# A change to a kernel

A Trainium2 kernel in Tile. Each change is traced through the code before it is run; then its result is given, and at the end why.

## The inputs

From the reference program:

~~~python
kernel_name = 'mk_gnn_preln_d1_gnn_r16_0e191d'
~~~

The reference program's inputs, by name, type and shape:

~~~text
x: float32 [3125, 768]
src: int32 [53125]
dst: int32 [53125]
L0_gnn_W1: float32 [768, 1024]
L0_gnn_a_src1: float32 [4, 256]
L0_gnn_a_dst1: float32 [4, 256]
L0_gnn_b1: float32 [1024]
L0_gnn_g1: float32 [1024]
L0_gnn_be1: float32 [1024]
L0_gnn_Wr1: float32 [768, 1024]
L0_gnn_br1: float32 [1024]
L0_gnn_W2: float32 [1024, 768]
L0_gnn_a_src2: float32 [1, 768]
L0_gnn_a_dst2: float32 [1, 768]
L0_gnn_b2: float32 [768]
L0_gnn_g2: float32 [768]
L0_gnn_be2: float32 [768]
L0_gnn_Wr2: float32 [1024, 768]
L0_gnn_br2: float32 [768]
~~~

## The kernel

This version passes the check below. Parts that the changes do not touch are left out, as marked.

~~~python
from contextlib import ExitStack
from itertools import count
import concourse.bass as bass
import concourse.tile as tile
from concourse import mybir
from concourse.bass import ds
from concourse.masks import make_identity
from concourse._compat import with_exitstack
F32 = mybir.dt.float32
F32R = mybir.dt.float32r
BF16 = mybir.dt.bfloat16
F8 = mybir.dt.float8e4
# ... lines 13 to 27 left out
S = J * 128
# ... lines 29 to 32 left out
WIN = 640
# ... lines 34 to 61 left out
):
# ... lines 63 to 71 left out
    Q = 125
# ... lines 73 to 87 left out
    NQ = 4 * NB
    W = WIN + 64
# ... lines 90 to 98 left out
    dram = ctx.enter_context(tc.tile_pool(name="dram", bufs=1, space=DRAM))
# ... lines 100 to 111 left out
    hot_d = dram.tile([NB, 128, WIN], F8, name="hot_d")
# ... lines 113 to 148 left out
        return bass.AP(tensor=vec.tensor, offset=vec.offset, ap=[[0, parts], [1, n]])
# ... lines 150 to 191 left out
    def divided(pool, v, shape, name, by=P):
# ... lines 193 to 206 left out
    def edge_list(ep, pe):
# ... lines 208 to 234 left out
        nc.gpsimd.dma_start(views_d, bass.AP(tensor=pk_d.tensor, offset=pk_d.offset, ap=[[32, EV], [1, W]]))
        yield
        cnt = ep.tile([Q, NQ + 3], F32, name="cnt")
# ... lines 238 to 244 left out
        for i in range(2):
            less = ep.tile([Q, F], BF16, name="less", bufs=2)
            nc.vector.tensor_scalar(less, d_f[:, :F], mark[:, 3 + i:4 + i], 0.0, op0=OP.is_lt, op1=OP.add,
                                    accum_out=below[:, i:i + 1])
        NT = NQ + 1
        nc.vector.tensor_scalar(cnt[:, :NT], iota_f[:Q, :NT], mark[:, 2:3], float(F), op0=OP.is_ge, op1=OP.mult)
        part = ep.tile([Q, NT], F32, name="part")
        for i in range(2):
            nc.vector.tensor_scalar(part, iota_f[:Q, :NT], mark[:, i:i + 1], below[:, i:i + 1],
                                    op0=OP.is_equal, op1=OP.mult)
            nc.vector.tensor_add(cnt[:, :NT], cnt[:, :NT], part)
        yield
        nc.vector.tensor_reduce(cnt[:, NT:NT + 1], own, axis=AX.X, op=OP.add)
        down = ep.tile([Q, F], F32, name="down")
        nc.vector.tensor_tensor(down, d_f[:, :F], d_f[:, 1:], OP.is_gt)
        nc.vector.tensor_reduce(cnt[:, NT + 1:], down, axis=AX.X, op=OP.add)
        nc.vector.tensor_tensor(below[:, 0:1], d_f[:, F - 1:F], mark[:, 5:6], OP.is_ge)
        nc.vector.scalar_tensor_tensor(cnt[:, NT + 1:], below[:, 0:1], 2.0, cnt[:, NT + 1:], op0=OP.mult, op1=OP.add)
# ... lines 263 to 265 left out
        nc.tensor.matmul(p_c[:1, :NQ + 3], ones, cnt, start=True, stop=True)
# ... lines 267 to 311 left out
    def windows(pe):
        with tc.tile_pool(name="cw", bufs=1, side="right", reuse_waits="tile") as ep:
# ... lines 314 to 354 left out
            v = w[:, :WIN]
            nc.vector.tensor_scalar(a[:, :WIN], v, 0.0, back[:n], op0=OP.is_gt, op1=OP.mult)
            nc.vector.tensor_add(v, v, a[:, :WIN])
            nc.sync.dma_start(tails[1:], w[:n - 1, 512:WIN])
            yield
            nc.vector.scalar_tensor_tensor(w[:, :P], tails, later[:n], w[:, :P], op0=OP.mult, op1=OP.add)
            r16 = ep.tile([n, 3, WIN], I16, name="r16")
            nc.vector.tensor_scalar(m[:, :WIN], v, CODE - 1, None, op0=OP.bitwise_and)
            nc.vector.tensor_scalar(m[:, :WIN], m[:, :WIN], 1.0, 0.0, op0=OP.subtract, op1=OP.max)
            nc.vector.tensor_scalar(r16[:, 1], m[:, :WIN], float(N - 1), None, op0=OP.min)
            nc.vector.tensor_scalar(r16[:, 2], r16[:, 1], P - 1, None, op0=OP.bitwise_and)
            nc.vector.tensor_scalar(a[:, :WIN], v, CODE.bit_length() - 1, None, op0=OP.logical_shift_right)
            nc.vector.scalar_tensor_tensor(m[:, :WIN], v, 0.0, a[:, :WIN], op0=OP.is_gt, op1=OP.add)
            nc.vector.tensor_scalar(r16[:, 0], m[:, :WIN], 1.0, None, op0=OP.subtract)
            for i, d in enumerate((rel16_d, src16_d, slo16_d)):
                for q in range(4):
                    e = WIN if q == 3 else 512
                    nc.sync.dma_start(d.rearrange("(b f) -> b f", f=S)[:, 512 * q:512 * q + e], r16[q::4, i, :e])
        with tc.tile_pool(name="wn", bufs=1, side="right", reuse_waits="tile") as ep:
# ... lines 374 to 420 left out
    def fold(abs_, w, nk, heads, cols, to):
        for h in range(heads):
            cs = slice(h * cols, (h + 1) * cols)
            for k in range(nk):
                for m in range(2):
                    nc.vector.scalar_tensor_tensor(abs_[2 + m][:, cs], w[:, k, cs], 1.0, abs_[m][:, cs],
                                                   op0=OP.mult, op1=OP.mult,
                                                   accum_out=to[:, k, m * heads + h:m * heads + h + 1])
# ... lines 429 to 454 left out
    def window(pool, b):
        t = pool.tile([128, WIN], I16, name="near", bufs=3)
        for q in range(4):
            o = b * S + 512 * q
            nc.sync.dma_start(t[32 * q:32 * q + 32], rel16_d[o:o + WIN][None, :].to_broadcast([32, WIN]))
        return t
    def one_hot(pool, list_, n, name, bufs=3):
# ... lines 462 to 468 left out
    def own_products(heads, pp, oh, tabd_b, bufs=1):
        n = 6 * heads
        pd = pp.tile([128, 512], F32, name="pd", bufs=bufs)[:, :J * n]
        for c in range(WIN // 128):
# ... lines 473 to 495 left out
    def rows_and_slots(heads, pp, tag, bufs):
        R, G = heads * NB, group_of(heads)
        def to_rows(t, xs):
            for j0 in range(0, J, 4):
# ... lines 500 to 504 left out
                nc.scalar.activation(xs[:, j0 * 128:(j0 + n) * 128], pq[:R, :n * 128], AF.Copy)
# ... lines 506 to 553 left out
    def totals(heads, al, alo, alo_d, keep, xs, pp, tag, bufs):
# ... lines 555 to 560 left out
        for i, _ in enumerate(to_slots(xs, lambda js, p: nc.scalar.activation(alo[:, js, heads:, :], p, AF.Copy))):
# ... lines 562 to 666 left out
    with tc.tile_pool(name="m1", bufs=1) as mp:
# ... lines 668 to 674 left out
        with tc.tile_pool(name="h0", bufs=1) as hp, tc.tile_pool(name="pm1", bufs=1, space=PSUM) as pm1, \
# ... lines 676 to 681 left out
            so = right.enter_context(tc.tile_pool(name="so1", bufs=1, side="right"))
            own = so.tile([128, J, 2 * H, NB], F32, name="own")
            tabs = so.tile([P, 3, H, NB], BF16, name="tabs")
            cnt = so.tile([128, NB], F32, name="cnt")
            with tc.tile_pool(name="w1", bufs=1) as wp, tc.tile_pool(name="d1", bufs=2) as dp, \
                    tc.tile_pool(name="pd1", bufs=1, space=PSUM) as pp, \
# ... lines 688 to 716 left out
                        h0[b] = later_in[i][:, :, o:o + r]
                    else:
                        i = soon.index(b)
                        if i % GB == 0:
                            groups.append(hp.tile([128, NK1, GB * P], F32, name=f"h0g{i // GB}"))
                        h0[b] = groups[-1][:, :, i % GB * P:i % GB * P + P]
                    xt = ring[:r, b % AHEAD]
                    for k0 in range(0, NK1, 3):
                        pt = pp.tile([128, 4, 128], F32, name="pt", bufs=3)
                        for k in range(3):
                            nc.tensor.transpose(pt[:, k, :r], xt[:, (k0 + k) * 128:(k0 + k + 1) * 128],
                                                ident[:r, :r])
                        nc.scalar.activation(h0[b][:, k0:k0 + 3, :], pt[:, :3, :r], AF.Relu)
                    if b + AHEAD < NB:
                        fetch(b + AHEAD)
                    for i in range(NG):
                        if b == late_in[i][-1]:
                            nc.sync.dma_start(h0T_d[i][:, :, :cols_of(i)], later_in[i])
                C = W1C // 3
                rows1 = {}
                known = 0
                saved = [9, 17, 23, NB]
                def product(b, i):
                    nonlocal known
                    r = rows_of(b)
                    if i == 0:
                        rows1[b] = wp.tile([P, 2 * C], F32, name="row", bufs=3)[:r]
                    row = wp.tile([P, HC - 2 * C], F32, name="rowa", bufs=3)[:r] if i == 2 else rows1[b]
                    o = 0 if i == 2 else i * C
                    pm = pm1.tile([128, 512], F32, name="pm", bufs=3)
                    for k in range(NK1):
                        nc.tensor.matmul(pm[:r, :C], h0[b][:, k, :], w1[:, k, i * C:(i + 1) * C],
                                         start=(k == 0), stop=(k == NK1 - 1))
                        if k == NK1 - 1:
                            e = min((i + 1) * C, HC) - i * C
                            nc.scalar.activation(row[:, o:o + e], pm[:r, :e], AF.Copy)
                            if e < C:
                                nc.scalar.activation(asad1[:r, b, :], pm[:r, e:C], AF.Copy)
                                known = b + 1
                                store_rows(nc.sync, table1[:, 2 * C:], b, row)
                                if known in saved:
                                    g0 = ([0] + saved)[saved.index(known)]
                                    nc.sync.dma_start(
                                        as1_d.rearrange("(b p) v -> p b v", p=128)[:, g0:known, :],
                                        asad1[:, g0:known, :H])
                            elif i == 1:
                                store_rows(nc.sync, table1[:, :2 * C], b, rows1.pop(b))
                        if k % 3 == 2:
                            yield
                ahead_of = [(0, 0), (1, 0), (0, 1), (2, 0), (1, 1), (2, 1)]
                rest = [(b, i) for b in range(3, NB) for i in range(2)]
                turns = {1: ahead_of[:2], 2: ahead_of[2:4], 3: ahead_of[4:], 4: [(0, 2), (1, 2)],
                         5: [(2, 2), (3, 2)], 6: [(4, 2), (5, 2)]}
                for b in range(7, NB + 1):
                    turns[b] = [(b - 1, 2)]
                    if 9 <= b < 14:
                        turns[b].append(rest.pop(0))
                def products(todo):
                    for b, i in todo:
                        yield from product(b, i)
                def fold_w2():
                    with tc.tile_pool(name="wf", bufs=2, side="right", reuse_waits="tile") as fp:
                        ab2 = fp.tile([128, 2, C2], F32, name="ab2", bufs=1)
                        for i, a in enumerate((a_src2, a_dst2)):
                            nc.sync.dma_start(ab2[:, i, :], bcast(a, C2, 128))
                        w2k = {}
                        def get(k):
                            if k < NK2:
                                w2k[k] = fp.tile([128, C2], F32, name="w2k")
                                nc.sync.dma_start(w2k[k], W2[k * 128:(k + 1) * 128, :])
                        get(0)
                        get(1)
                        yield
                        for k in range(NK2):
                            for i in range(2):
                                t = fp.tile([128, C2], F32, name="w2t", bufs=1)
                                nc.vector.scalar_tensor_tensor(t, w2k[k], 1.0, ab2[:, i, :], op0=OP.mult, op1=OP.mult,
                                                               accum_out=wa2[:, k, i:i + 1])
                            get(k + 2)
                            if k % 2:
# ... lines 797 to 803 stand in the diff
                        yield
                        def table(b0, b1):
                            n = b1 - b0
                            part = parts_of(sb, asad1[:, b0:b1].rearrange("p b v -> p (b v)"), n * 2 * H, "own%d" % b0)
                            t = sb.tile([P, n, 4, 3, 2 * H], BF16, name="tabd%d" % b0)
                            v = lambda i: part[:, i, :].rearrange("p (b v) -> p b v", v=2 * H)
                            by_quarter(t, v, n, H)
                            for i in range(3):
                                nc.vector.tensor_copy(tabs[:, i, :, b0:b1], v(i)[:, :, :H].rearrange("p b h -> p h b"))
                            for b in range(b0, b1):
                                tabd[b] = t[:, b - b0]
                        cuts = [0, 6, 12, 17, 20, 22, 23, 24, NB]
                        upto = dict(zip(cuts[:-1], cuts[1:]))
# ... lines 817 to 826 stand in the diff
                                table(b, upto[b])
                            if b:
                                own_values(own, b - 1, own_products(H, pp, ohs.pop(b - 1), tabd[b - 1]))
                            yield
                def beside():
                    with tc.tile_pool(name="fa", bufs=1, side="right", reuse_waits="tile") as ap:
                        abs1 = folded(ap, H, C1, a_src1, a_dst1, nc.sync)
                        yield
                        yield from fold(abs1, w1, NK1, H, C1, w1[:, :, HC:])
                    with tc.tile_pool(name="el", bufs=1, side="right", reuse_waits="tile") as ep:
                        yield from edge_list(ep, pp)
                    lists = windows(pp)
                    next(lists)
                    for _ in range(9):
                        yield
                    for _ in lists:
                        yield
                    yield from fold_w2()
                    yield from own_lookups()
                work = beside()
                quota = {-2: 1, -1: 0, 0: 1, 1: 2, 2: 2, 3: 3, 4: 3, 5: 3, 6: 3, 7: 3}
                for b in range(2):
                    fetch(b)
                for b in range(-2, NB + 1):
                    if b == -2:
                        nc.vector.memset(w1[:, :, 0:HC:C], 0.0)
                        for i in range(3):
                            cs = slice(i * C, min((i + 1) * C, HC))
                            for k in range(NK1):
                                nc.gpsimd.dma_start(w1[:, k, cs], W1[k * 128:(k + 1) * 128, cs])
                    if b + 2 < NB and b > 3:
                        stats(b + 2)
                    if b == -1:
                        for i in range(2, AHEAD):
                            fetch(i)
                    if 0 <= b + 1 < NB:
                        normal(b + 1)
                    if 0 <= b < NB:
                        flip(b)
                    if b <= 3:
                        stats(b + 2)
                    todo = products(turns.get(b, ()))
                    for i in range(3):
                        for _ in range(2 if b < 7 else 1 if i < 2 else 9):
                            next(todo, None)
                        if i < quota.get(b, 1 if b < 14 else 2):
                            next(work, None)
                    for _ in todo:
                        pass
                wr1 = mp.tile([128, NK1, HC], F32, tag="B", name="wr1")
                for k in range(NK1):
                    nc.sync.dma_start(wr1[:, k, :], Wr1[k * 128:(k + 1) * 128, :])
                def early():
                    for gi in range(EARLY):
                        for m in range(NK2):
                            if m % 2 == 0:
                                rt = hp.tile([128, GB, 2, P], F32, name="rt", bufs=2)
                            pm = pm1.tile([128, 512], F32, name="pm", bufs=3)
                            for k in range(NK1):
                                nc.tensor.matmul(pm, wr1[:, k, m * 128:(m + 1) * 128], groups[gi][:, k, :],
                                                 start=(k == 0), stop=(k == NK1 - 1))
                                if k == NK1 - 1:
                                    nc.scalar.activation(rt[:, :, m % 2, :], pm.rearrange("p (b n) -> p b n", n=P),
                                                         AF.Identity, bias=br1_c[:, m:m + 1])
                                    if m % 2:
                                        for i in range(GB):
                                            nc.sync.dma_start(r1T_d[soon[gi * GB + i]][:, m - 1:m + 1, :], rt[:, i])
                                yield
                def alphas():
                    ready = []
                    for b in gathered:
                        got = so.tile([128, J, H], F32, name="got", bufs=3)
                        for j in range(J):
                            nc.gpsimd.indirect_dma_start(
                                out=got[:, POS[j], :], out_offset=None, in_=as1_d[:, :],
                                in_offset=bass.IndirectOffsetOnAxis(ap=idx_s[:, b * J + j:b * J + j + 1], axis=0))
                        ready.append((got, b))
                        if len(ready) > 1:
                            t, o = ready.pop(0)
                            nc.gpsimd.tensor_copy(al1[:, :, :, o], t)
# ... lines 907 to 926 left out
            with tc.tile_pool(name="pq1", bufs=1, space=PSUM) as pp:
                with tc.tile_pool(name="sb1", bufs=1) as sb:
                    n = J * H * NB
                    pick = scr[:, :n].rearrange("p (j h b) -> p j h b", h=H, b=NB)
                    def ends_of_lists():
                        of_i = sb.tile([128, 128], I32, name="of_i")
                        nc.vector.tensor_scalar(of_i, iota_i, 5, None, op0=OP.logical_shift_right)
                        of_f = sb.tile([128, 128], F32, name="of_f")
                        nc.vector.tensor_copy(of_f, of_i)
                        tri = sb.tile([128, 128], F32, name="tri")
                        nc.vector.tensor_scalar(tri, iota_f, node_f, None, op0=OP.is_ge)
                        yield
                        same = sb.tile([128, 128], F32, name="same")
                        nc.vector.tensor_scalar(same, of_f, quarter_f, None, op0=OP.is_equal)
                        nc.vector.tensor_tensor(tri, tri, same, OP.mult)
                        spot = sb.tile([4, 128], F32, name="spot")
                        nc.vector.tensor_scalar(spot, of_f[:4], node_f[:4], None, op0=OP.is_equal)
                        mine_f = sb.tile([128, 4], F32, name="mine_f")
# ... lines 945 to 947 left out
                        nc.tensor.matmul(held_p[:NB, :4], cnt, mine_f, start=True, stop=True)
                        held = sb.tile([NB, 4], F32, name="held")
                        nc.vector.tensor_copy(held, held_p[:NB, :4])
                        yield
                        begin = sb.tile([NB, 4], F32, name="begin")
# ... lines 953 to 960 left out
                        turned = sb.tile([4, NB], F32, name="turned")
                        nc.vector.tensor_copy(turned, begin_p[:4, :NB])
                        yield
                        nc.vector.tensor_scalar(has[:, 0], cnt, 0.5, None, op0=OP.is_gt)
# ... lines 965 to 967 left out
                        nc.tensor.matmul(upto_p[:, :NB], tri, cnt, start=True, stop=False)
                        nc.tensor.matmul(upto_p[:, :NB], spot, turned, start=False, stop=True)
                        upto = sb.tile([128, NB], F32, name="upto")
                        nc.vector.tensor_copy(upto, upto_p[:, :NB])
                        yield
                        yield from last_slots(sb, upto)
# ... lines 974 to 977 left out
                    for n, b in enumerate(looked):
                        for _ in range((n + 1) * 112 // len(looked) - n * 112 // len(looked)):
                            next(fill, None)
                        t = sb.tile([128, S], I16, name="s", bufs=2)
                        nc.sync.dma_start(t, slo16_d[b * S:(b + 1) * S][None, :].to_broadcast([128, S]))
                        ohs = one_hot(sb, t, S, "ohs")
                        ohh = sb.tile([128, J, NB], BF16, name="ohh", bufs=3)
# ... lines 985 to 987 left out
                        source_values(H, al1, b, pp, 4, group_of(H), ohs, tabs, ohh, pick)
# ... lines 989 to 991 left out
                    none = sb.tile([128, NB * J], F32, name="none")
                    nc.vector.tensor_scalar(none, rel_s, 0.0, float(CODE), op0=OP.is_lt, op1=OP.mult)
                    nc.vector.tensor_tensor(idx_k, none, idx_s, OP.add)
                with tc.tile_pool(name="sr1", bufs=1) as sr:
# ... lines 996 to 998 left out
        with tc.tile_pool(name="w2", bufs=1, reuse_waits="tile") as wp, tc.tile_pool(name="e1", bufs=2, reuse_waits="tile") as ep, \
                tc.tile_pool(name="a1", bufs=1, reuse_waits="tile") as ap, \
                tc.tile_pool(name="g1", bufs=1, reuse_waits="tile") as gp, tc.tile_pool(name="pg1", bufs=1, space=PSUM) as pp:
# ... lines 1002 to 1047 left out
            def end1(b, z, share):
# ... lines 1049 to 1092 left out
                for i, (pm, (o, n)) in enumerate(zip(pms, halves)):
                    m = min(n, C2 + 1 - o)
                    nc.scalar.activation(row[:, o:o + m], pm[half_at(b, i), :m], AF.Copy)
# ... lines 1096 to 1099 left out
    with tc.tile_pool(name="m2", bufs=1, reuse_waits="tile") as mp, \
            tc.tile_pool(name="pg2", bufs=1, space=PSUM, reuse_waits="tile") as pp:
# ... lines 1102 to 1104 left out
        def small(shape, name, dt=F32, bufs=1):
# ... lines 1106 to 1117 left out
        def load_hot(b):
            if b < NB:
                hots[b] = small([128, WIN], "hot", F8, 3)
                nc.sync.dma_start(hots[b], hot_d[b])
        pens[0] = small([128, WIN], "pen")
        xrs = {0: small([128, C2], "xr", bufs=5)}
        load_hot(0)
        e0 = small([P, WIN], "e")
        w0 = small([128, WIN], "w", bufs=2)
# ... lines 1127 to 1190 left out
        def values(b, k):
            for j in ROUNDS[k]:
                if (b, j) in gs:
                    nc.scalar.activation(slots[b % 2][:, POS[j], :], gs[b, j][:, C2:C2 + 1].to_broadcast([128, 32]), AF.Copy)
        def penalty(b):
            if b < NB:
                pen = pens[b] = pens.get(b) or small([128, WIN], "pen")
# ... lines 1198 to 1201 left out
        def softmax(b):
# ... lines 1203 to 1205 left out
            for c in range(WIN // 128):
# ... lines 1207 to 1209 left out
            e, e0 = e0 or small([P, WIN], "e"), None
            nc.vector.tensor_tensor_reduce(out=e, in0=mix[:, :WIN], in1=pen, scale=1.0, scalar=-BIG,
                                           op0=OP.add, op1=OP.max, accum_out=top)
# ... lines 1213 to 1216 left out
            nc.scalar.activation(e, e, AF.Exp, bias=top, accum_out=v[:, 0:1])
# ... lines 1218 to 1220 left out
            for c in range(WIN // 128):
                nc.tensor.transpose(mix[:, c * 128:(c + 1) * 128], e[:, c * 128:(c + 1) * 128], ident)
            yield
            w, w0 = w0 or small([128, WIN], "w", bufs=2), None
            nc.vector.tensor_copy(w[:, :512], mix[:, :512])
            nc.scalar.activation(w[:, 512:], mix[:, 512:WIN], AF.Copy)
# ... lines 1227 to 1325 left out
):
# ... lines 1327 to 1346 left out
    dram = ctx.enter_context(tc.tile_pool(name="dram", bufs=1, space=DRAM))
# ... lines 1348 to 1371 left out
        return bass.AP(tensor=vec.tensor, offset=vec.offset, ap=[[0, parts], [1, n]])
    def rows(t, b):
        return t[b * P:(b + 1) * P, :]
    def edges_prologue():
        with tc.tile_pool(name="ep", bufs=1) as ep, tc.tile_pool(name="epp", bufs=1, space=PSUM) as epp:
# ... lines 1377 to 1493 left out
    def dense(pool, psum, b, zT, nk, w, wa, wr, br_b, heads, cols, R, table, res_d):
# ... lines 1495 to 1508 left out
        for i in range(2):
# ... lines 1510 to 1513 left out
            nc.scalar.activation(row[:, i * f:(i + 1) * f], pm[:, :f], AF.Copy)
# ... lines 1515 to 1524 left out
    def attend(heads, cols, R, table):
# ... lines 1526 to 1532 left out
        with tc.tile_pool(name="gp", bufs=1) as gp, tc.tile_pool(name="lw", bufs=2) as lw, \
                tc.tile_pool(name="lp", bufs=1, space=PSUM) as lp:
# ... lines 1535 to 1548 left out
            def weigh(pipe, iv, loaded):
# ... lines 1550 to 1562 left out
                nc.scalar.activation(ohT, po[:, :TB, :P], AF.Copy)
# ... lines 1564 to 1599 left out
                for j in range(TB):
                    for h in range(heads):
                        c = g[:, j, h * cols:(h + 1) * cols]
                        nc.scalar.activation(c, c, AF.Copy, scale=ex[:, j, h:h + 1])
# ... lines 1604 to 1627 left out
    with tc.tile_pool(name="w1", bufs=1) as wp, tc.tile_pool(name="d1", bufs=2) as dp:
# ... lines 1629 to 1633 left out
        with tc.tile_pool(name="wr1", bufs=1) as wrp, tc.tile_pool(name="pd1", bufs=1, space=PSUM) as pp:
# ... lines 1635 to 1652 left out
    with tc.tile_pool(name="wr2", bufs=1) as wp, tc.tile_pool(name="d2", bufs=2) as dp, \
            tc.tile_pool(name="pd2", bufs=1, space=PSUM) as pp:
# ... lines 1655 to 1666 left out
        for b in range(NB):
# ... lines 1668 to 1680 left out
            hT = transposed(dp, pp, z, NK2, AF.Copy)
            dense(dp, pp, b, hT, NK2, w2, wa2, wr2, vecs["br2"], 1, C2, R2, table2, res2_d)
    attend(1, C2, R2, table2)
    with tc.tile_pool(name="v3", bufs=1) as wp, tc.tile_pool(name="d3", bufs=3) as dp:
# ... lines 1685 to 1721 left out
    for i, (shape, dtype) in enumerate(_OUTS):
# ... lines 1723 to 1729 left out
~~~

## The check

Each version is built for the chip and then run in the instruction-level simulator with its race detector on. The run must end, and the outputs must be finite and agree with the reference within bounds. A version can fail by a data race, a semaphore race, a deadlock, NaN or inf, wrong values, a read of memory that it has not written, or a refusal by the build. The simulator fills memory that was never written with NaN and refuses most reads of bytes that still belong to an earlier tile. Tile gives a tile its slot at its first write; tiles of one tag take their slots in the order in which the code first writes them, while other ready work may be reordered; a deadlock over slots is found when the kernel is built.

## Change 1, to the kernel above

~~~diff
--- before.py
+++ after.py
@@ -797,7 +797,6 @@
                                 yield
                 def own_lookups():
                     with tc.tile_pool(name="sd1", bufs=1, side="right", reuse_waits="tile") as sb:
-                        junk = sb.tile([128, WIN], BF16, name="junk")
                         ohs, tabd = {}, {}
                         ds_ = {b: window(sb, b) for b in range(3)}
                         yield
@@ -817,10 +816,11 @@
                         for b in range(NB + 1):
                             if b < NB:
                                 ohs[b] = one_hot(sb, ds_.pop(b), WIN, "ohd")
-                                nc.gpsimd.dma_start(hot_d[b], ohs[b])
                                 if b + 3 < NB:
                                     ds_[b + 3] = window(sb, b + 3)
-                                nc.scalar.activation(junk, ohs[b], AF.Copy, accum_out=cnt[:, b:b + 1])
+                                hot = sb.tile([128, WIN], F8, name="hot", bufs=3)
+                                nc.scalar.activation(hot, ohs[b], AF.Copy, accum_out=cnt[:, b:b + 1], saturate=False)
+                                nc.sync.dma_start(hot_d[b], hot)
                             if b in upto:
                                 while known < min(upto[b] + 1, NB):
                                     yield
~~~

### Trace

1. The diff, hunk by hunk.
 - Hunk 1 removes `junk`, a [128, 640] BF16 tile of tag "junk" in pool "sd1" (bufs=1).
 - Hunk 2 removes `nc.gpsimd.dma_start(hot_d[b], ohs[b])`, a queue DMA from the one-hot tile to `hot_d`.
 - Hunk 2 adds `hot`, [128, 640] F8, tag "hot", bufs=3, in "sd1". It redirects the `activation` output to `hot`, keeps `accum_out=cnt[:, b:b + 1]`, passes `saturate=False`, and adds `nc.sync.dma_start(hot_d[b], hot)`.
 - The window prefetch `ds_[b + 3] = window(sb, b + 3)` keeps its place before the activation.

2. Dtypes of the moved store. `hot_d = dram.tile([NB, 128, WIN], F8, name="hot_d")` is F8. The body of `one_hot` is left out, but its neighbours name BF16 (`ohh` is BF16, `junk` was BF16). If `ohs[b]` is BF16, the old DMA cast to F8, which the Trainium skill's DMA page allows only on the GpSimd queue. Does the new SP-queue DMA cast? Its source `hot` is F8 and its destination `hot_d[b]` is F8, shape [128, 640] on both sides. No cast remains, so the SP queue is legal for it.

3. Values of the new F8 tile. A one-hot contains 0 and 1, both exact in float8e4. ScalarE computes in fp32 and converts on output, and Copy yields the same 0 or 1. The later reader `nc.sync.dma_start(hots[b], hot_d[b])` fills an F8 tile of the same shape, so bytes and layout are those of the former cast.

4. Does `cnt` change? `accum_out` adds the fp32 results along the free dimension, as the activation-table page of the Trainium skill describes. The input is still `ohs[b]`, 640 elements, and the output dtype changes from BF16 to F8. Even a sum taken after rounding would be over exact 0s and 1s. `cnt` is F32 [128, NB] and column b is written once per b. Counts up to 640 are exact.

5. Is the operand `saturate=False` accepted by `activation`? No other printed call passes it to `activation`. The argument looks like the handling of overflow in an F8 conversion. If the builder lacked the keyword, the call would be refused; nothing printed shows its signature, and the Trainium skill does not say. With values 0 and 1, either saturation setting gives the same numbers. This stays a residual risk of H, and not an established fault.

6. Slots of "hot". Trips: b=0 takes slot 0, b=1 slot 1, b=2 slot 2, b=3 needs slot 0 again. The readers of b=0's tile are one DMA to `hot_d[0]`; it depends only on the activation of b=0. The release therefore needs no later instruction. Middle trip b=12 waits for the store of b=9; the last trip with a tile is NB-1, and at b=NB the `if b < NB` branch is skipped. No wait cycle is formed by that tag.

7. Does the slot wait on ScalarE block anything that the store needs? The store sits on the SP queue, with window loads and `store_rows(nc.sync, ...)` around it. At b=3 the trip traces window 6 (slot 0 of "near", bufs=3) before the store of `hot` 3. Window 6 waits for the last reader of window 3, which is `one_hot` of b=3, traced just before it. Store 3 waits for the activation of b=3, which waits for `ohs[3]` and store 0, already earlier on SP. Every dependency points backwards in code order. The inner part of `one_hot` is left out, but it is unchanged.

8. Lifetime of `ohs[b]`. Formerly its readers were the GpSimd DMA, the activation, and `own_products` in trip b+1. Now the DMA reader is gone. With bufs=3, "ohd" is released no later than before; the remaining readers are both retained.

9. Space in "sd1". Removed: 640 × 2 = 1280 bytes per partition. Added: 3 × 640 × 1 = 1920 bytes. Growth is 640 bytes per partition. The pool is on the right side with many tiles left out, so the total cannot be formed. The printed `tabd` tiles are persistent for eight cuts, so headroom is unknown; a growth this small leaves a modest risk.

10. Ordering through DRAM. `hot_d` is a tile of the pool "dram", so its accesses are tracked. The reader in `load_hot` comes in layer 2, traced long afterwards, and waits for the SP store by its semaphore. `reuse_waits="tile"` on "sd1" governs what its own tiles wait for, not handing the memory on. The last stores of `hot` still read the pool as it closes, but they are tile accesses, so the release counts them just as it counted the GpSimd DMA on `ohs`.

11. Who writes `hot` before its read? The activation writes all 128 × 640 elements: `ohs[b]` was likewise read in full into the [128, WIN] `junk`. The DMA then reads the whole tile. Removing `junk` also removes a write-after-write chain on ScalarE; no printed line names `junk` afterwards.

12. Weighing. The riskiest new access is the SP store `nc.sync.dma_start(hot_d[b], hot)`; `hot = sb.tile([128, WIN], F8, name="hot", bufs=3)` closes its dtype question, since source and destination are both F8. Remaining risks, in order, are a refusal of `saturate=False` or of space in "sd1", neither supported by a printed line. The forecast is that the version passes.

Verdict before the run: it passes the check (chance of passing: 85 in 100).

### Result

The version passed the check.

## Why change 1 passed

A near version was refused by the build:

~~~text
ValueError: only gpsimd can initiate dmas that cast (dtypes that differ, or float32r to float32r), but attempted to cast in_=AP(tensor=Tile(name='ohd_1372', shape=VecI64([128, 640]), dtype=dt.bfloat16, base_partition=0, manual_sbuf_range=None, manual_base_name=None, donated_from=None), offset=0, ap=[[640, 128], [1, 640]], const_val=None, runtime_checks=(), dep_tracking_offset=None) to out=AP(tensor=Tile(name='hot_d_76', shape=VecI64([25, 128, 640]), dtype=dt.float8e4, base_partition=0, manual_sbuf_range=None, manual_base_name=None, donated_from=None), offset=0, ap=[[640, 128], [1, 640]], const_val=None, runtime_checks=(), dep_tracking_offset=None)
[cut]
~~~

From that version to this one:

~~~diff
--- before.py
+++ after.py
@@ -798,5 +798,4 @@
                 def own_lookups():
                     with tc.tile_pool(name="sd1", bufs=1, side="right", reuse_waits="tile") as sb:
-                        junk = sb.tile([128, WIN], BF16, name="junk")
                         ohs, tabd = {}, {}
                         ds_ = {b: window(sb, b) for b in range(3)}
@@ -818,8 +817,9 @@
                             if b < NB:
                                 ohs[b] = one_hot(sb, ds_.pop(b), WIN, "ohd")
-                                nc.scalar.dma_start(hot_d[b], ohs[b])
                                 if b + 3 < NB:
                                     ds_[b + 3] = window(sb, b + 3)
-                                nc.scalar.activation(junk, ohs[b], AF.Copy, accum_out=cnt[:, b:b + 1])
+                                hot = sb.tile([128, WIN], F8, name="hot", bufs=3)
+                                nc.scalar.activation(hot, ohs[b], AF.Copy, accum_out=cnt[:, b:b + 1], saturate=False)
+                                nc.sync.dma_start(hot_d[b], hot)
                             if b in upto:
                                 while known < min(upto[b] + 1, NB):
~~~

The store is where this could most easily have broken. `ohs[b]` is bfloat16 and `hot_d` is float8e4, so a direct store casts. The near version issued `nc.scalar.dma_start(hot_d[b], ohs[b])`, and the build refused it: "only gpsimd can initiate dmas that cast", naming the `ohd` tile as bfloat16 and `hot_d` as float8e4. That rule comes from the message, and the DMA page of the Trainium skill states the same one.

The passing version moves the conversion into the ScalarE instruction that already counted the edges: `nc.scalar.activation(hot, ohs[b], AF.Copy, accum_out=cnt[:, b:b + 1], saturate=False)` writes the F8 tile `hot`. Then `nc.sync.dma_start(hot_d[b], hot)` copies F8 to F8, which the SP queue may issue. The starting kernel was protected differently: its casting store was `nc.gpsimd.dma_start(hot_d[b], ohs[b])`.

The count is still taken from `ohs[b]`. The inputs are one-hot 0s and 1s by name, the body of `one_hot` being left out; both values are exact in F8. `hot` is written over all 128 × 640 elements before its store, and its three buffers are reused only after the store three trips earlier. The build accepted `saturate=False` and the space.

On a chip. No chip run of this version is shown, and a pass in the simulator leaves that open.

The trace in hindsight. The forecast was right. Step 2 decided it: it inferred a BF16 `ohs[b]` and found that the new store has equal dtypes; the message confirms the BF16. The recounts hold: 640 × 2 = 1280 bytes removed, 3 × 640 = 1920 added, growth 640 per partition; trip 12 reuses the slot of trip 9. The result settles step 5, where the signature of `activation` was not printed, and step 9, where the pool total could not be formed. Steps 2 to 4 and 8 leaned on the left-out body of `one_hot`; step 10 on how the pool's release counts a DMA still reading.

To carry over. To carry over, as a rule: when a store moves from the GpSimd queue to SP or ACT, compare the dtypes of its two ends; if they differ, one cure is that a compute instruction writes the destination's dtype into a tile first (not for float32r, where float32r to float32r counts as a cast too).
